# Reordering of the attention pipeline step across the tensor, scalar and vector engines, with the value projection moved one step later

A Trainium2 kernel in raw Bass, reviewed for correctness before it was run.

## The reference

~~~python
import numpy as np
import jax
import jax.numpy as jnp
def _softmax(x, axis=-1):
    return jax.nn.softmax(x, axis=axis)
def _gelu(x):
    return jax.nn.gelu(x, approximate=True)
def _silu(x):
    return jax.nn.silu(x)
def _sigmoid(x):
    return jax.nn.sigmoid(x)
def _layernorm(x, axis=-1, eps=1e-05):
    m = jnp.mean(x, axis=axis, keepdims=True)
    v = jnp.var(x, axis=axis, keepdims=True)
    return (x - m) / jnp.sqrt(v + eps)
def _scatter_add(tgt, idx, src, axis=0):
    return tgt.at[idx].add(src)
def _segment_sum(src, seg, n):
    return jax.ops.segment_sum(src, seg, n)
kernel_name = 'mk_flamingo_gated_d1_seqx_r4_4ac406'
def setup_inputs(seed: int=0):
    np.random.seed(seed)
    _w = jnp.asarray
    def _rec_inputs():
        import jax
        import jax.numpy as jnp
        _rk = jax.random.key(seed)
        x = -0.0002928 + 1 * jax.random.normal(jax.random.fold_in(_rk, 1), (128, 128, 256), jnp.float32)
        _lenS = 128 - jax.random.randint(jax.random.fold_in(_rk, 7), (128,), 0, max(1, 128 // 4) + 1, jnp.int32)
        _lenS2 = 128 - jax.random.randint(jax.random.fold_in(_rk, 8), (128,), 0, max(1, 128 // 4) + 1, jnp.int32)
        _ctx_1024P = jax.random.normal(jax.random.fold_in(_rk, 11), (128, 16, 256), jnp.float32)
        _ctx_1024c = jax.random.dirichlet(jax.random.fold_in(_rk, 511), 0.3 * jnp.ones((16,), jnp.float32), (128, 128))
        _ctx_1024t = jnp.einsum('bsk,bkd->bsd', _ctx_1024c, _ctx_1024P)
        _ctx_1024t = _ctx_1024t * jax.lax.rsqrt(jnp.mean(jnp.square(_ctx_1024t)) + 1e-12) * 0.953939
        ctx_1024 = -1.39393e-06 + 0.999914 * (_ctx_1024t + 0.3 * jax.random.normal(jax.random.fold_in(_rk, 611), (128, 128, 256), jnp.float32))
        fside_Bx16xSxS2_0 = 9.80324e-05 + 1.00009 * jax.random.normal(jax.random.fold_in(_rk, 12), (128, 16, 128, 128), jnp.float32)
        _g = jax.random.normal(jax.random.fold_in(_rk, 9001), (2, 1), jnp.float32)
        _g = jnp.sign(_g) * jnp.maximum(jnp.abs(_g), 1.0) + (_g == 0) * 1.0
        g_xattn = _g[0]
        g_ffn = _g[1]
        return (x, ctx_1024, fside_Bx16xSxS2_0, g_xattn, g_ffn)
    x, ctx_1024, fside_Bx16xSxS2_0, g_xattn, g_ffn = _rec_inputs()
    def _L0_xattn_setup():
        import jax, jax.numpy as jnp
        import numpy as np
        HIDDEN = 256
        HEADS = 16
        D = HIDDEN // HEADS
        RANK = 8
        ALPHA = 16.0
        SCALING = ALPHA / RANK
        SCALE = D ** (-0.5)
        def _lora_proj(x, W, b, A, B):
            base = jnp.einsum('bsh,oh->bso', x, W) + b
            low = jnp.einsum('bsh,rh->bsr', x, A)
            return base + SCALING * jnp.einsum('bsr,or->bso', low, B)
        key = jax.random.key(seed)
        ks = jax.random.split(key, 20)
        Bt, S = (2, 512)
        inp = {'q': jax.random.normal(ks[0], (Bt, S, HIDDEN), dtype=jnp.float32), 'k': jax.random.normal(ks[1], (Bt, S, HIDDEN), dtype=jnp.float32), 'v': jax.random.normal(ks[2], (Bt, S, HIDDEN), dtype=jnp.float32), 'attn_bias': jax.random.normal(ks[3], (Bt, HEADS, S, S), dtype=jnp.float32)}
        sd = HIDDEN ** (-0.5)
        for i, name in enumerate(['q', 'k', 'v']):
            base = 4 + 4 * i
            inp[f'W{name}'] = jax.random.normal(ks[base + 0], (HIDDEN, HIDDEN), dtype=jnp.float32) * sd
            inp[f'b{name}'] = jnp.zeros((HIDDEN,), dtype=jnp.float32)
            inp[f'A{name}'] = jax.random.normal(ks[base + 1], (RANK, HIDDEN), dtype=jnp.float32) * sd
            inp[f'B{name}'] = jnp.zeros((HIDDEN, RANK), dtype=jnp.float32)
        return inp
    _L0_xattn_all = _L0_xattn_setup()
    _L0_xattn_in = {k: v for k, v in _L0_xattn_all.items() if k in ('Wq', 'bq', 'Aq', 'Bq', 'Wk', 'bk', 'Ak', 'Bk', 'Wv', 'bv', 'Av', 'Bv')}
    del _L0_xattn_all
    def _L0_ffn_setup():
        import jax, jax.numpy as jnp
        import numpy as np
        H = 256
        I = 256
        E = 8
        key = jax.random.key(seed)
        ks = jax.random.split(key, 8)
        s = 0.02
        x = jax.random.normal(ks[0], (4, 512, H), dtype=jnp.float32)
        Wg = jax.random.normal(ks[1], (H, E), dtype=jnp.float32) * s
        bg = jnp.zeros((E,), dtype=jnp.float32)
        W1 = jax.random.normal(ks[2], (E, H, I), dtype=jnp.float32) * s
        b1 = jnp.zeros((E, I), dtype=jnp.float32)
        W2 = jax.random.normal(ks[3], (E, I, H), dtype=jnp.float32) * s
        b2 = jnp.zeros((E, H), dtype=jnp.float32)
        return {'x': x, 'Wg': Wg, 'bg': bg, 'W1': W1, 'b1': b1, 'W2': W2, 'b2': b2}
    _L0_ffn_all = _L0_ffn_setup()
    _L0_ffn_in = {k: v for k, v in _L0_ffn_all.items() if k in ('Wg', 'bg', 'W1', 'b1', 'W2', 'b2')}
    del _L0_ffn_all
    return {'x': x, 'ctx_1024': ctx_1024, 'fside_Bx16xSxS2_0': fside_Bx16xSxS2_0, 'g_xattn': g_xattn, 'g_ffn': g_ffn, 'L0_xattn_Wq': _L0_xattn_in['Wq'], 'L0_xattn_bq': _L0_xattn_in['bq'], 'L0_xattn_Aq': _L0_xattn_in['Aq'], 'L0_xattn_Bq': _L0_xattn_in['Bq'], 'L0_xattn_Wk': _L0_xattn_in['Wk'], 'L0_xattn_bk': _L0_xattn_in['bk'], 'L0_xattn_Ak': _L0_xattn_in['Ak'], 'L0_xattn_Bk': _L0_xattn_in['Bk'], 'L0_xattn_Wv': _L0_xattn_in['Wv'], 'L0_xattn_bv': _L0_xattn_in['bv'], 'L0_xattn_Av': _L0_xattn_in['Av'], 'L0_xattn_Bv': _L0_xattn_in['Bv'], 'L0_ffn_Wg': _L0_ffn_in['Wg'], 'L0_ffn_bg': _L0_ffn_in['bg'], 'L0_ffn_W1': _L0_ffn_in['W1'], 'L0_ffn_b1': _L0_ffn_in['b1'], 'L0_ffn_W2': _L0_ffn_in['W2'], 'L0_ffn_b2': _L0_ffn_in['b2']}
def reference(x, ctx_1024, fside_Bx16xSxS2_0, g_xattn, g_ffn, L0_xattn_Wq, L0_xattn_bq, L0_xattn_Aq, L0_xattn_Bq, L0_xattn_Wk, L0_xattn_bk, L0_xattn_Ak, L0_xattn_Bk, L0_xattn_Wv, L0_xattn_bv, L0_xattn_Av, L0_xattn_Bv, L0_ffn_Wg, L0_ffn_bg, L0_ffn_W1, L0_ffn_b1, L0_ffn_W2, L0_ffn_b2):
    import jax
    import jax.numpy as jnp
    def _L0_xattn_ref(q, k, v, attn_bias, Wq, bq, Aq, Bq, Wk, bk, Ak, Bk, Wv, bv, Av, Bv):
        import jax, jax.numpy as jnp
        import numpy as np
        HIDDEN = 256
        HEADS = 16
        D = HIDDEN // HEADS
        RANK = 8
        ALPHA = 16.0
        SCALING = ALPHA / RANK
        SCALE = D ** (-0.5)
        def _lora_proj(x, W, b, A, B):
            base = jnp.einsum('bsh,oh->bso', x, W) + b
            low = jnp.einsum('bsh,rh->bsr', x, A)
            return base + SCALING * jnp.einsum('bsr,or->bso', low, B)
        Bt, S, _ = q.shape
        qh = _lora_proj(q, Wq, bq, Aq, Bq).reshape(Bt, S, HEADS, D)
        kh = _lora_proj(k, Wk, bk, Ak, Bk).reshape(Bt, S, HEADS, D)
        vh = _lora_proj(v, Wv, bv, Av, Bv).reshape(Bt, S, HEADS, D)
        scores = jnp.einsum('bqhd,bkhd->bhqk', qh * SCALE, kh) + attn_bias
        p = jax.nn.softmax(scores, axis=-1)
        out = jnp.einsum('bhqk,bkhd->bqhd', p, vh)
        return out.reshape(Bt, S, HEADS * D)
    def _L0_ffn_ref(x, Wg, bg, W1, b1, W2, b2):
        import jax, jax.numpy as jnp
        import numpy as np
        H = 256
        I = 256
        E = 8
        B, S, Hd = x.shape
        xf = x.reshape(-1, Hd)
        logits = xf @ Wg + bg
        gates = jax.nn.softmax(logits, axis=-1)
        idx = jnp.argmax(gates, axis=-1)
        h = jax.nn.gelu(jnp.einsum('th,ehi->tei', xf, W1) + b1, approximate=False)
        y = jnp.einsum('tei,eih->teh', h, W2) + b2
        out = jnp.take_along_axis(y, idx[:, None, None], axis=1)[:, 0, :]
        return out.reshape(B, S, Hd)
    x = x + jnp.tanh(g_xattn[0]) * _L0_xattn_ref(_layernorm(x, axis=-1), ctx_1024, ctx_1024, fside_Bx16xSxS2_0, L0_xattn_Wq, L0_xattn_bq, L0_xattn_Aq, L0_xattn_Bq, L0_xattn_Wk, L0_xattn_bk, L0_xattn_Ak, L0_xattn_Bk, L0_xattn_Wv, L0_xattn_bv, L0_xattn_Av, L0_xattn_Bv)
    x = x + jnp.tanh(g_ffn[0]) * _L0_ffn_ref(_layernorm(x, axis=-1), L0_ffn_Wg, L0_ffn_bg, L0_ffn_W1, L0_ffn_b1, L0_ffn_W2, L0_ffn_b2)
    return x
_drawn_inputs = setup_inputs
def setup_inputs(seed=0):
    import zlib
    import numpy as np
    out = dict(_drawn_inputs(seed))
    spreads = {'L0_xattn_bq': (0.0, 0.1),
     'L0_xattn_Bq': (0.0, 0.1),
     'L0_xattn_bk': (0.0, 0.8),
     'L0_xattn_Bk': (0.0, 0.1),
     'L0_xattn_bv': (0.0, 0.1),
     'L0_xattn_Bv': (0.0, 0.1),
     'L0_ffn_bg': (0.0, 0.1),
     'L0_ffn_b1': (0.0, 0.539),
     'L0_ffn_b2': (0.0, 0.1)}
    factors = {}
    for name, (base, spread) in spreads.items():
        noise = np.random.default_rng([zlib.crc32(name.encode()), seed]).standard_normal(out[name].shape)
        drawn = base * np.exp(spread * noise) if base else spread * noise
        out[name] = jnp.asarray(drawn.astype(out[name].dtype))
    for name, factor in factors.items():
        out[name] = (out[name] * factor).astype(out[name].dtype)
    return out
~~~

## The kernel before

This version passed the check below.

Parts that the change does not touch are left out, as marked.

~~~python
from contextlib import ExitStack
import concourse.bass as bass
from concourse import mybir
F32 = mybir.dt.float32
I32 = mybir.dt.int32
BF16 = mybir.dt.bfloat16
ALU = mybir.AluOpType
ACT = mybir.ActivationFunctionType
AX = mybir.AxisListType
P = 128
N = 128
HID = 256
KC = HID // P
HEADS = 16
D = HID // HEADS
RANK = 8
LORA = 16.0 / RANK
EXPERTS = 8
EPS = 1e-5
TOKENS = N * P
U = 8
FT = 256
HALVES = FT // P
TILES = 72
FU = 8
NO_TOKEN = 1 << 20
LIST = EXPERTS * TOKENS + TILES * FT
CELL = 32
STRIP = 32
STRIPS = P // STRIP
C_ID, C_TRI, C_ONE, C_IOTA, C_BASE = 0, 128, 256, 384, 416
C_HALF = 448
C_ODD, C_EVEN = 449, 450
C_END = 451
R_M, R_J, R_J256 = 0, EXPERTS * (TOKENS // FT), EXPERTS * (TOKENS // FT) + TILES * EXPERTS
R_END = R_J256 + TILES
class At:
# ... lines 38 to 44 left out
    def per(self, m, mul=1, add=0):
        v = (self.k // m) * mul + add
        return self.i * (self.width // m * mul) + v
    def minus(self, lag):
        return At(self.i, self.k - lag, self.width)
    def reached(self, least):
# ... lines 51 to 60 left out
def flamingo_block(nc, x, ctx_in, bias, g_xattn, g_ffn, wqT, bq, aq, bqT, wkT, bk, ak, bkT, wvT, bv, av, bvT,
                   wg, bg, w1, w2, b2, consts, row_consts, ids_const, out):
    ctx = ExitStack()
    with ctx:
        def sb(name, shape, dt=F32):
            return ctx.enter_context(nc.sbuf_tensor(name, shape, dt))
        def sem(name):
            return ctx.enter_context(nc.semaphore(name))
        x2_dram = nc.dram_tensor("x2_dram", (TOKENS, HID), F32, kind="Internal").ap()
        list_dram = nc.dram_tensor("list_dram", (LIST, 1), I32, kind="Internal").ap()
# ... lines 71 to 80 left out
        W = {w: sb(f"w{w}", [P, KC, HID]) for w in "qkv"}
        A = {w: sb(f"a{w}", [RANK, HID]) for w in "qkv"}
        B = {w: sb(f"b{w}", [RANK, HID]) for w in "qkv"}
# ... lines 84 to 98 left out
        XT = sb("XT", [P, 2, 2 * KC, 2 * P])
        QT = sb("QT", [P, 2, KC, 2 * P])
        KT = sb("KT", [P, 2, KC, 2, 2, P])
        V = sb("V", [P, 8, HEADS, CELL])
        PT = sb("PT", [P, 2, HEADS * P])
        OT = sb("OT", [P, HEADS // 4 * P])
# ... lines 105 to 111 left out
        L = sb("L", [P, 4, EXPERTS])
        lmax, key, pick = sb("lmax", [P, 4]), sb("key", [P, 4, EXPERTS]), sb("pick", [P, 4])
        OH = sb("OH", [P, 4, EXPERTS])
        CNT = sb("CNT", [P, 5, EXPERTS])
# ... lines 116 to 141 left out
        bank = [ctx.enter_context(nc.psum_tensor(f"bank{i}", [P, 512], F32)) for i in range(8)]
# ... lines 143 to 161 left out
        tr_ready, pt_ready = sem("tr_ready"), sem("pt_ready")
        o_ready, y_ok = sem("o_ready"), sem("y_ok")
        ot_ready, ot_evac = sem("ot_ready"), sem("ot_evac")
        rden_ok, x2_ok = sem("rden_ok"), sem("x2_ok")
        x2_out = [sem(f"x2_out{i}") for i in range(2)]
        x2t_ready, x2t_evac = sem("x2t_ready"), sem("x2t_evac")
        l_ok, lmax_ok, lt_ok, key_ok, pick_ok, oh_ok, cnt0_ok, cnt_ok = (
            sem(t) for t in ("l_ok", "lmax_ok", "lt_ok", "key_ok", "pick_ok", "oh_ok", "cnt0_ok", "cnt_ok"))
# ... lines 170 to 182 left out
        SETUP_DMAS = 20
        SETUP_OPS = 13
# ... lines 185 to 189 left out
        LOOP = (2, N // U - 1)
        FIRST, LAST = -6, N + 9
        FLOOP = (1, TILES // FU - 1)
        FFIRST, FLAST = -5, TILES + 1
        block = ctx.enter_context(nc.Block())
        def seq(i, k, lag):
            t = At(i, k - lag, U)
            if isinstance(i, int) and not 0 <= i * U + k - lag < N:
                return None
            return t
        def tile(i, k, lag):
            t = At(i, k - lag, FU)
            if isinstance(i, int) and not 0 <= i * FU + k - lag < TILES:
                return None
            return t
        def norms_at(i, k):
            which = [n for n, lag in enumerate((-5, 2)) if seq(i, k, lag)]
            return (which[0], which[-1] + 1) if which else None
        @block.sync
        def _(sp):
# ... lines 210 to 229 left out
            sp.wait_ge(s_bv, 4)
            sp.dma_start(bv_rows[0:3, :], bv_parts[:].rearrange("o p h -> o (p h)")).then_inc(bv_in, 16)
            def step(i, k):
                t = seq(i, k, -6)
                if t:
                    if t.reached(4):
                        sp.wait_ge(xt_ready, t.n(1, -3))
                        sp.nop(nofuse=True)
                    sp.dma_start(ctx_sb[:, t.slot(4), :], ctx_seq[t.n()]).then_inc(ctx_inn[t.slot(4)], 16)
                done = seq(i, k, 2)
                if done:
                    sp.wait_ge(x2_ok, done.n(1, 1))
                    sp.nop(nofuse=True)
                    sp.dma_start(x2_seq[done.n()], x2[:, done.slot(2), :]).then_inc(x2_out[done.slot(2)], 16)
                if t:
                    if t.reached(8):
                        if not done:
                            sp.wait_ge(x2_ok, t.n(1, -7))
                            sp.nop(nofuse=True)
                        sp.wait_ge(xn_ok, t.n(1, -7))
                        sp.nop(nofuse=True)
                    sp.dma_start(x_sb[:, t.slot(8), :], x_seq[t.n()]).then_inc(x_in[t.slot(8)], 16)
                t = seq(i, k, -3)
                if t:
                    if t.reached(4):
                        sp.wait_ge(tr_ready, t.n(4, -12))
                        sp.nop(nofuse=True)
                    for h in range(0, HEADS, 8):
                        sp.dma_start(sc[:, t.slot(4), h * P:(h + 8) * P].rearrange("p (h k) -> p h k", h=8),
# ... lines 259 to 263 left out
            def fstep(i, k):
                t = tile(i, k, -5)
                if t:
                    if t.reached(8):
                        sp.wait_ge(og_out[t.slot(2)], t.per(2, 16 * HALVES, -48 * HALVES))
                        sp.nop(nofuse=True)
                    b = sp.value_load(tile_b[0:1, bass.ds(t.n(), 1)], min_val=0, max_val=LIST - FT)
                    sp.dma_start(ids[:, t.slot(8), :],
# ... lines 272 to 274 left out
                if t:
                    if t.reached(4):
                        sp.wait_ge(y_ready, t.n(1, -3))
                        sp.nop(nofuse=True)
                    e = sp.value_load(tile_e[0:1, bass.ds(t.n(), 1)], min_val=0, max_val=EXPERTS - 1)
                    sp.dma_start(w1_sb[:, t.slot(4)], w1[e]).then_inc(w1_in[t.slot(4)], 16)
# ... lines 281 to 286 left out
        def _(pool):
            nc.gpsimd.memset(empty[:], NO_TOKEN).then_inc(s_setg, 1)
            nc.gpsimd.memset(V[:], 1.0).then_inc(s_setg, 1)
            nc.gpsimd.memset(bv_rows[:], 0.0).then_inc(s_setg, 1)
            pool.wait_ge(s_setd, SETUP_OPS)
            pool.wait_ge(s_list0, 16)
# ... lines 293 to 297 left out
            def step(i, k):
                t = seq(i, k, 10)
                if t:
                    pool.wait_ge(slot_ok, t.per(4, 1, 1))
                    pool.nop(nofuse=True)
                    g, j = t.k // 4 % 2, t.slot(4)
                    nc.gpsimd.indirect_dma_start(
                        list_dram, bass.IndirectOffsetOnAxis(ap=slot_i[:, g, j:j + 1], axis=0),
                        ids4_i[:, g, j:j + 1], None).then_inc(ids_out[g], 16)
                cur = seq(i, k, 0)
                if cur:
                    subtract_max(cur, 0)
                    subtract_max(cur, 1)
                norms = norms_at(i, k)
                if norms:
                    a, b = norms
                    here = At(i, k, U)
                    pool.wait_ge(ve_ok, here.n(1, 6))
                    if seq(i, k, -4):
                        pool.wait_ge(xn_ok, here.n(1, 5))
                    if seq(i, k, 3):
                        pool.wait_ge(xn2_ok, here.n(1, -2))
                    nc.gpsimd.tensor_tensor(rs[:, a:b, 0], ve[:, a:b, 0], minus_half.broadcast_to([P, b - a]),
                                            ALU.pow).then_inc(rs_ok, 1)
# ... lines 322 to 324 left out
            def fstep(i, k):
                t = tile(i, k, -3)
                if t:
                    pool.wait_ge(idc_ok, t.n(1, 1))
                    if t.reached(8):
                        pool.wait_ge(og_ok, t.n(1, -7))
                    pool.nop(nofuse=True)
                    for a in range(HALVES):
                        nc.gpsimd.indirect_dma_start(
# ... lines 334 to 337 left out
                if t:
                    pool.wait_ge(og_ok, t.n(1, 1))
                    pool.nop(nofuse=True)
                    for a in range(HALVES):
                        nc.gpsimd.indirect_dma_start(
                            out_rows, bass.IndirectOffsetOnAxis(ap=ids[:, t.slot(8), a:a + 1], axis=0),
                            og[:, t.slot(2), a, :], None, bounds_check=TOKENS - 1, oob_is_err=False
                        ).then_inc(og_out[t.slot(2)], 16)
                t = tile(i, k, -2)
# ... lines 347 to 350 left out
            run_steps(pool, FFIRST, FLAST, FU, FLOOP, fstep)
        @block.tensor
        def _(pe):
            mm = nc.tensor.matmul
            pe.wait_ge(s_set, 16 * SETUP_DMAS)
            for n, w in enumerate("qkv"):
                for c in range(KC):
                    ins = mm(bank[n][:, c * HID:(c + 1) * HID], A[w][:, c * P:(c + 1) * P], B[w][:],
                             start=True, stop=True)
            ins.then_inc(s_setp, 1)
            pe.wait_ge(s_setd, SETUP_OPS)
            pe.wait_ge(bv_in, 16)
            def scores(t):
                pair, sq = t.k // 2 % 2, t.slot(2)
                if sq == 0:
                    pe.wait_ge(q_evac, t.per(2, 1, 1))
                    pe.wait_ge(k_evac, t.per(2, 1, 1))
                if t.reached(1):
                    pe.wait_ge(s_used, t.n(4))
                for c in range(KC):
                    for j in range(STRIPS):
                        rows = slice(STRIP * j, STRIP * j + STRIP)
                        ins = mm(b_s[j][:, 2 * P * c:2 * P * c + 2 * P], QT[rows, pair, c, P * sq:P * sq + P],
                                 KT[rows, pair, c, sq].rearrange("p e k -> p (e k)"), start=True, stop=True,
                                 tile_position=(STRIP * j, 0))
                        if c == KC - 1:
                            ins.then_inc(s_ready, 1)
            def turn(t, q):
                if q % 2 == 0:
                    pe.wait_ge(sub_ok, t.n(2, q // 2 + 1))
                if q >= 2 or t.reached(1):
                    pe.wait_ge(pt_ready, t.n(4, q - 1))
                for h in range(4):
                    o = 512 * q + P * h
                    ins = nc.tensor.transpose(b_t[q % 2][:, P * h:P * h + P], sc[:, t.slot(4), o:o + P], ident)
                ins.then_inc(tr_ready, 1)
            def step(i, k):
                nxt, late, cur, prev, fin, old, gate = (seq(i, k, lag) for lag in (-4, -2, 0, 1, 2, 3, 4))
                was_nxt, was_late, was_gate, was_grp = (seq(i, k, lag) for lag in (-3, -1, 5, 6))
                if cur:
                    pe.wait_ge(v_evac, nxt.n() if nxt else N)
                    if gate:
                        pe.wait_ge(x2t_evac, gate.n(1, 1))
                    scores(cur)
                if prev:
                    turn(prev, 0)
                    turn(prev, 1)
                if was_nxt and was_nxt.slot(2) == 1:
                    pe.wait_ge(q_evac, was_nxt.per(2, 1, 1))
                if was_late and was_late.slot(2) == 0:
                    pe.wait_ge(k_evac, was_late.per(2, 1, 1))
                if fin:
                    pe.wait_ge(pt_ready, fin.n(4, 4))
                    if fin.reached(1):
                        pe.wait_ge(ot_evac, fin.n())
                    pe.wait_ge(xt_evac, nxt.n() if nxt else N)
                    for h in range(HEADS):
                        j = h % 4
                        ins = mm(b_x[CELL * j:CELL * j + CELL, P * (h // 4):P * (h // 4) + P],
                                 V[:, fin.slot(8), h, :], PT[:, fin.slot(2), P * h:P * h + P],
                                 start=True, stop=True, tile_position=(0, CELL * j))
                    ins.then_inc(ot_ready, 1)
                if old:
                    pe.wait_ge(xn2_ok, old.n(1, 1))
                    if cur:
                        pe.wait_ge(s_used, cur.n(4, 2))
                    else:
                        pe.wait_ge(s_used, 4 * N)
                        pe.wait_ge(x2t_evac, old.n())
                    for c in range(KC):
                        ins = nc.tensor.transpose(b_x2[:, c * P:c * P + P],
                                                  xn2[:, old.slot(2), c * P:c * P + P], ident)
                    ins.then_inc(x2t_ready, 1)
                ins = None
                grp = seq(i, k, 5)
                if old:
                    pe.wait_ge(x2_ok, old.n())
                elif was_gate:
                    pe.wait_ge(l_ok, was_gate.n(1, 1))
                if fin:
                    pe.wait_ge(ot_evac, fin.n(1, 1))
                    for g in range(HEADS // 4):
                        ins = nc.tensor.transpose(b_o[:, P * g:P * g + P], OT[:, P * g:P * g + P], ident)
                if gate:
                    pe.wait_ge(x2t_evac, gate.n(1, 1))
                    for c in range(KC):
                        ins = mm(log_ps, x2T[:, gate.slot(2), c, :], wg_sb[:, c, :],
                                 start=(c == 0), stop=(c == KC - 1))
                if grp and grp.slot(4) == 3:
                    pe.wait_ge(cnt_ok, grp.per(4, 4, 4))
                    mm(pos_ps, tri, OH[:], start=True, stop=False)
                    ins = mm(pos_ps, ones, CNT[:, 0:4, :], start=False, stop=True)
                if ins:
                    ins.then_inc(o_ready, 1)
                if nxt:
                    pair, tok = nxt.k // 2 % 2, P * nxt.slot(2)
                    pe.wait_ge(xn_ok, nxt.n(1, 1))
                    pe.wait_ge(ctx_inn[nxt.slot(4)], nxt.per(4, 16, 16))
                    if nxt.reached(1):
                        pe.wait_ge(xt_evac, nxt.n())
                    if fin:
                        pe.wait_ge(ot_evac, fin.n(1, 1))
                    for c in range(KC):
                        nc.tensor.transpose(b_x[:, c * P:c * P + P],
                                            xn[:, nxt.slot(2), c * P:c * P + P], ident)
                    for c in range(KC):
                        ins = nc.tensor.transpose(b_x[:, (KC + c) * P:(KC + c) * P + P],
                                                  ctx_sb[:, nxt.slot(4), c * P:c * P + P], ident)
                    ins.then_inc(xt_ready, 1)
                if prev:
                    turn(prev, 2)
                    turn(prev, 3)
                if nxt:
                    pe.wait_ge(xt_evac, nxt.n(1, 1))
                    if cur:
                        pe.wait_ge(s_used, cur.n(4, 1))
                    elif nxt.reached(1):
                        pe.wait_ge(v_evac, nxt.n())
                    mm(b_v[:, 0:HID], top3[:], bv_rows[:], start=True, stop=False)
                    for c in range(KC):
                        ins = mm(b_v[:, 0:HID], XT[:, pair, KC + c, tok:tok + P], W["v"][:, c, :],
                                 start=False, stop=(c == KC - 1))
                    ins.then_inc(v_ready, 1)
                if nxt and nxt.slot(2) == 1:
                    for o in range(KC):
                        for c in range(KC):
                            ins = mm(b_x[:, 256 * o:256 * o + 256], W["q"][:, c, o * P:o * P + P],
                                     XT[:, pair, c, :], start=(c == 0), stop=(c == KC - 1))
                    ins.then_inc(q_ready, 1)
                if late and late.slot(2) == 0:
                    pair = late.k // 2 % 2
                    pe.wait_ge(xt_evac, nxt.n(1, 1) if nxt else N)
                    if fin:
                        pe.wait_ge(ot_evac, fin.n(1, 1))
                    for o in range(KC):
                        for c in range(KC):
                            ins = mm(b_x[:, 256 * o:256 * o + 256], W["k"][:, c, o * P:o * P + P],
                                     XT[:, pair, KC + c, :], start=(c == 0), stop=(c == KC - 1))
                    ins.then_inc(k_ready, 1)
            run_steps(pe, FIRST, LAST, U, LOOP, step)
            pe.wait_ge(pos_ok, N // 4)
            mm(b_o[:, 0:EXPERTS], ones, CNT[:, 4, :], start=True, stop=True).then_inc(c_ready, 1)
            def fstep(i, k):
                t = tile(i, k, 0)
                if t:
# ... lines 496 to 499 left out
                    for o in range(KC):
                        for c in range(KC):
                            ins = mm(bank[2 + t.slot(2)][:, FT * o:FT * o + FT],
                                     w1_sb[:, t.slot(4), c * HID + o * P:c * HID + o * P + P],
                                     xgT[:, t.slot(2), c, :], start=(c == 0), stop=(c == KC - 1))
                    ins.then_inc(h_ready, 1)
                t = tile(i, k, -1)
                if t:
# ... lines 508 to 510 left out
                    for c in range(KC):
                        for a in range(HALVES):
                            o = c * FT + a * P
                            ins = nc.tensor.transpose(bank[t.slot(2)][:, o:o + P],
                                                      xgn[:, t.slot(2), a, c * P:c * P + P], ident)
                    ins.then_inc(gt_ready, 1)
                t = tile(i, k, 1)
                if t:
# ... lines 519 to 522 left out
                    for a in range(HALVES):
                        y_half = bank[6 + t.slot(2)][:, HID * a:HID * a + HID]
                        mm(y_half, ones[0:1, :], b2_sb[:, t.slot(4), :], start=True, stop=False)
                        for c in range(KC):
                            ins = mm(y_half, hT[:, t.slot(2), c, a * P:a * P + P],
                                     w2_sb[:, t.slot(4), c * HID:c * HID + HID], start=False, stop=(c == KC - 1))
                    ins.then_inc(y_ready, 1)
            run_steps(pe, FFIRST, FLAST, FU, FLOOP, fstep)
        @block.scalar
        def _(act):
            act.wait_ge(s_set, 16 * SETUP_DMAS)
            nc.scalar.activation(tg[:], g_raw[:], ACT.Tanh).then_inc(s_seta, 1)
            act.wait_ge(s_setd, SETUP_OPS)
            act.wait_ge(s_setg, 2)
            def queries(t):
                pair = t.k // 2 % 2
                act.wait_ge(q_ready, t.per(2, 1, 1))
                if t.reached(4):
                    act.wait_ge(s_ready, t.n(4, -8))
                for o in range(KC):
                    ins = nc.scalar.activation(QT[:, pair, o, :], b_x[:, 256 * o:256 * o + 256],
                                               ACT.Identity, bias=bq_col[:, o:o + 1])
                ins.then_inc(q_evac, 1)
            def keys(t):
                pair = t.k // 2 % 2
                act.wait_ge(k_ready, t.per(2, 1, 1))
                if t.reached(4):
                    act.wait_ge(s_ready, t.n(4, -8))
                for o in range(KC):
                    for e in range(2):
                        ins = nc.scalar.activation(
                            KT[:, pair, o, :, e, :], b_x[:, 256 * o:256 * o + 256].rearrange("p (s k) -> p s k", s=2),
                            ACT.Identity, bias=bk_half[:, e, o:o + 1], scale=half_rows[e])
                ins.then_inc(k_evac, 1)
            def normalise(t, n, at, rows, dst, done, turned):
                act.wait_ge(shift_ok, at)
                if t.reached(2):
                    act.wait_ge(turned, t.n(1, -1))
                nc.scalar.activation(dst[:, t.slot(2), :], rows, ACT.Identity, bias=shift[:, n, :],
                                     scale=rs[:, n, :]).then_inc(done, 1)
            def probs(t, q):
                act.wait_ge(tr_ready, t.n(4, q + 1))
                if q == 0 and t.reached(2):
                    act.wait_ge(ot_ready, t.n(1, -1))
                nc.scalar.activation(PT[:, t.slot(2), 512 * q:512 * q + 512], b_t[q % 2][:],
                                     ACT.Exp).then_inc(pt_ready, 1)
            def step(i, k):
                nxt, late, prev, fin, old = (seq(i, k, lag) for lag in (-4, -2, 1, 2, 3))
                if prev:
                    probs(prev, 0)
                    probs(prev, 1)
                if old:
                    normalise(old, 1, At(i, k, U).n(1, 5), x2[:, old.slot(2), :], xn2, xn2_ok, x2t_ready)
                if nxt:
                    normalise(nxt, 0, At(i, k, U).n(1, 5), x_sb[:, nxt.slot(8), :], xn, xn_ok, xt_ready)
                if fin:
                    act.wait_ge(ot_ready, fin.n(1, 1))
                    if fin.reached(1):
                        act.wait_ge(o_ready, fin.n())
                    nc.scalar.copy(OT[:], b_x[:]).then_inc(ot_evac, 1)
                if old:
                    act.wait_ge(x2t_ready, old.n(1, 1))
                    if old.reached(2):
                        act.wait_ge(o_ready, old.n(1, 1))
                    nc.scalar.copy(x2T[:, old.slot(2)], b_x2[:, 0:HID].rearrange("p (c t) -> p c t", t=P)
                                   ).then_inc(x2t_evac, 1)
                if nxt:
                    pair, tok = nxt.k // 2 % 2, P * nxt.slot(2)
                    act.wait_ge(xt_ready, nxt.n(1, 1))
                    if nxt.reached(4):
                        act.wait_ge(q_ready, nxt.per(2, 1, -1))
                        act.wait_ge(k_ready, nxt.per(2, 1, -1))
                    nc.scalar.copy(XT[:, pair, :, tok:tok + P],
                                   b_x[:].rearrange("p (c t) -> p c t", t=P)).then_inc(xt_evac, 1)
                if prev:
                    probs(prev, 2)
                if nxt:
                    act.wait_ge(v_ready, nxt.n(1, 1))
                    if nxt.reached(8):
                        act.wait_ge(ot_ready, nxt.n(1, -7))
                    nc.scalar.copy(V[:, nxt.slot(8), :, 0:D],
                                   b_v[:, 0:HID].rearrange("p (h d) -> p h d", d=D)).then_inc(v_evac, 1)
                if prev:
                    probs(prev, 3)
                if nxt and nxt.slot(2) == 1:
                    queries(nxt.minus(1))
                if late and late.slot(2) == 0:
                    keys(late)
            run_steps(act, FIRST, LAST, U, LOOP, step)
            def fstep(i, k):
                t = tile(i, k, 0)
                if t:
                    act.wait_ge(h_ready, t.n(1, 1))
                    if t.reached(2):
                        act.wait_ge(y_ready, t.n(1, -1))
                    for o in range(KC):
                        ins = nc.scalar.activation(hT[:, t.slot(2), o, :],
                                                   bank[2 + t.slot(2)][:, FT * o:FT * o + FT], ACT.Gelu,
                                                   bias=w1_sb[:, t.slot(4), KC * HID + o:KC * HID + o + 1])
                    ins.then_inc(h_ok, 1)
                t = tile(i, k, -1)
                if t:
                    act.wait_ge(gt_ready, t.n(1, 1))
                    if t.reached(2):
                        act.wait_ge(h_ready, t.n(1, -1))
                    nc.scalar.copy(xgT[:, t.slot(2)], bank[t.slot(2)][:].rearrange("p (c t) -> p c t", t=FT)
                                   ).then_inc(gt_evac, 1)
            run_steps(act, FFIRST, FLAST, FU, FLOOP, fstep)
        @block.vector
        def _(dve):
# ... lines 633 to 644 left out
            nc.vector.tensor_scalar(bv_row[:], bv_row[:], tg[0:1, 0:1], None, ALU.mult).then_inc(s_setd, 1)
            nc.vector.memset(top3[:], 0.0).then_inc(s_setd, 1)
            for e in range(2):
                nc.vector.tensor_scalar(bk_half[:, e, :], bk_col[:], half_rows[e], None, ALU.mult).then_inc(s_setd, 1)
            dve.wait_ge(s_setd, 12)
            nc.vector.memset(top3[0:3, :], 1.0).then_inc(s_setd, 1)
            dve.wait_ge(s_setd, SETUP_OPS)
            nc.vector.tensor_copy(bv_parts[:, 0, :], bv_row[:]).then_inc(s_bv, 1)
# ... lines 653 to 658 left out
            def row_apply(src, dst, mv, rs, rs_s, done, at, free=None):
# ... lines 660 to 662 left out
                nc.vector.tensor_scalar(dst, src, mv[:, 0:1], rs, ALU.subtract, ALU.mult).then_inc(done, 1)
            def add_bias(t, q):
                if q == 0:
                    dve.wait_ge(bias_in[t.slot(4)], t.per(4, 32, 32))
                dve.wait_ge(s_ready, t.n(4, q + 1))
                s = sc[:, t.slot(4), 512 * q:512 * q + 512]
                nc.vector.tensor_tensor(s, b_s[q][:], s, ALU.add).then_inc(s_used, 1)
            def row_max(t, h):
                dve.wait_ge(s_used, t.n(4, 2 * h + 2))
                if h == 0 and t.reached(2):
                    dve.wait_ge(sub_ok, t.n(2, -2))
                nc.vector.tensor_reduce(
                    negmax[:, t.slot(2), 8 * h:8 * h + 8],
                    sc[:, t.slot(4), 1024 * h:1024 * h + 1024].rearrange("p (h k) -> p h k", h=8),
                    AX.X, ALU.max, negate=True).then_inc(max_ok, 1)
            def stats(t, n):
                if t and n == 0:
                    dve.wait_ge(x_in[t.slot(8)], t.per(8, 16, 16))
                    nc.vector.bn_stats(st[:, 0, :], x_sb[:, t.slot(8), :]).then_inc(st_ok[0], 1)
                if t and n == 1:
                    dve.wait_ge(x2_ok, t.n(1, 1))
                    nc.vector.bn_stats(st[:, 1, :], x2[:, t.slot(2), :]).then_inc(st_ok[1], 1)
            def aggregate(t, n):
                if t:
                    dve.wait_ge(st_ok[n], t.n(1, 1))
                    dve.nop(nofuse=True)
                    nc.vector.bn_aggr(mv[:, n, :], st[:, n, :]).then_inc(mv_ok[n], 1)
            def pick_experts(t):
# ... lines 691 to 712 left out
                dve.wait_ge(pos_ok, g)
                nc.vector.tensor_tensor(where[:], where[:], OH[:], ALU.mult).then_inc(where_ok, 1)
                dve.wait_ge(where_ok, g)
                nc.vector.tensor_reduce(slot_f[:], where[:], AX.X, ALU.add).then_inc(slotf_ok, 1)
                dve.wait_ge(slotf_ok, g)
                if t.reached(11):
                    dve.wait_ge(ids_out[t.k // 4 % 2], t.per(8, 64))
                if t.reached(7):
                    dve.wait_ge(ids4_next, t.per(4))
                nc.vector.tensor_copy(ids4_i[:, t.k // 4 % 2, :], ids4[:]).then_inc(ids4_ok, 1)
                nc.vector.tensor_copy(slot_i[:, t.k // 4 % 2, :], slot_f[:]).then_inc(slot_ok, 1)
                dve.wait_ge(ids4_ok, g)
                nc.vector.tensor_scalar(ids4[:], ids4[:], float(4 * P), None, ALU.add).then_inc(ids4_next, 1)
            def step(i, k):
                cur, done, gate, ahead = seq(i, k, 0), seq(i, k, 2), seq(i, k, 4), seq(i, k, -5)
                grp, was_grp = seq(i, k, 5), seq(i, k, 6)
                here = At(i, k, U)
                if grp and grp.slot(4) == 3:
                    pick_experts(grp)
                if was_grp and was_grp.slot(4) == 3:
                    list_slots(was_grp)
                if cur:
                    add_bias(cur, 0)
                norms = norms_at(i, k - 1)
                if norms:
                    a, b = norms
                    dve.wait_ge(rs_ok, here.n(1, 5))
                    nc.vector.scalar_tensor_tensor(out=shift[:, a:b, 0], in0=mv[:, a:b, 0], scalar=-1.0,
                                                   in1=rs[:, a:b, 0], op0=ALU.mult, op1=ALU.mult).then_inc(shift_ok, 1)
                if cur:
                    add_bias(cur, 1)
                    row_max(cur, 0)
                    add_bias(cur, 2)
                    add_bias(cur, 3)
                    row_max(cur, 1)
                if here.reached(2) and (gate or done or grp):
                    dve.wait_ge(o_ready, here.n(1, -1))
                    if gate:
                        if gate.slot(4) == 0 and gate.reached(4):
                            dve.wait_ge(oh_ok, gate.per(4))
                        nc.vector.tensor_tensor(L[:, gate.slot(4), :], log_ps, bg_all[:], ALU.add).then_inc(l_ok, 1)
                    if grp and grp.slot(4) == 3:
                        nc.vector.tensor_tensor(where[:], pos_ps, ebase, ALU.add).then_inc(pos_ok, 1)
                    if done:
                        nc.vector.reciprocal(rden[:], o_ps[:, :, D]).then_inc(rden_ok, 1)
                        stats(ahead, 0)
                        dve.wait_ge(rden_ok, done.n(1, 1))
                        y = o_ps[:, :, 0:D]
                        nc.vector.tensor_tensor(y, y, rden[:].unsqueeze(2).broadcast_to([P, HEADS, D]),
                                                ALU.mult).then_inc(y_ok, 1)
                        aggregate(ahead, 0)
                        dve.wait_ge(y_ok, done.n(1, 1))
                        if done.reached(2):
                            dve.wait_ge(x2_out[done.slot(2)], done.per(2, 16))
                            dve.wait_ge(xn2_ok, done.n(1, -1))
                        nc.vector.tensor_tensor(x2[:, done.slot(2), :].rearrange("p (h d) -> p h d", d=D), y,
                                                x_sb[:, done.slot(8), :].rearrange("p (h d) -> p h d", d=D),
# ... lines 770 to 789 left out
            M = TOKENS // FT
# ... lines 791 to 809 left out
            def fstep(i, k):
                t = tile(i, k, -1)
                if t:
                    for a in range(HALVES):
                        row_apply(xg[:, t.slot(8), a, :], xgn[:, t.slot(2), a, :], mvg[:, a, :], rsg[:, a:a + 1],
                                  rsg_ok, xgn_ok, t.n(1, 1),
                                  (gt_ready, t.n(1, -1)) if a == 0 and t.reached(2) else None)
                t = tile(i, k, 2)
                if t:
# ... lines 819 to 826 left out
                if t:
# ... lines 828 to 830 left out
                    for a in range(HALVES):
                        dve.wait_ge(stg_ok, t.n(HALVES, a + 1))
                        dve.nop(nofuse=True)
                        nc.vector.bn_aggr(mvg[:, a, :], stg[:, a, :]).then_inc(mvg_ok, 1)
                    dve.wait_ge(mvg_ok, t.n(HALVES, HALVES))
# ... lines 836 to 844 left out
def kernel(**inputs):
# ... lines 846 to 858 left out
    for w in "qkv":
        wt, b, bt = a[f"L0_xattn_W{w}"].T, a[f"L0_xattn_b{w}"], a[f"L0_xattn_B{w}"].T
        if w != "v":
            wt, b, bt = strips(wt), np.ascontiguousarray(strips(b).reshape(KC, P).T), strips(bt)
        b = b.reshape(1, HID) if w == "v" else b
        arrays[f"w{w}T"], arrays[f"b{w}"], arrays[f"b{w}T"] = chunks(wt), b, np.ascontiguousarray(bt)
        arrays[f"a{w}"] = a[f"L0_xattn_A{w}"]
# ... lines 866 to 879 left out
    c[:, C_IOTA:C_IOTA + 32] = np.tile(np.arange(EXPERTS), 4)
    c[:, C_BASE:C_BASE + 32] = np.tile(np.arange(EXPERTS) * TOKENS, 4)
    r = np.zeros((1, R_END), np.float32)
    r[0, R_M:R_J] = np.tile(np.arange(TOKENS // FT) * FT, EXPERTS)
# ... lines 884 to 886 left out
    arrays["ids_const"] = (np.arange(P)[:, None] + P * np.arange(4)[None, :]).astype(np.float32)
    nc = bacc.Bacc("TRN2", target_bir_lowering=False, num_devices=1)
    order = ["x", "ctx_in", "bias", "g_xattn", "g_ffn", "wqT", "bq", "aq", "bqT", "wkT", "bk", "ak", "bkT",
             "wvT", "bv", "av", "bvT", "wg", "bg", "w1", "w2", "b2", "consts", "row_consts", "ids_const"]
    aps = [nc.dram_tensor(f"in_{n}", arrays[n].shape, mybir.dt.from_np(arrays[n].dtype), kind="ExternalInput").ap()
           for n in order]
    out = nc.dram_tensor("out_0", (N, P, HID), F32, kind="ExternalOutput").ap()
# ... lines 894 to 897 left out
~~~

## The change

The change reshuffles each software-pipelined attention step so that the tensor and scalar engines wait on each other less. The value projection runs one step after its sequence is transposed (`val`, lag -3) and sits between the two halves of the probability transposes. The transposes of the second layernorm's rows move to after the output transposes and the next input's transposes. The scalar engine's work is put in the same order, and the vector engine computes `shift` before its first bias add so that the normalised rows are ready sooner.

~~~diff
--- before.py
+++ after.py
@@ -384,46 +384,48 @@
                     o = 512 * q + P * h
                     ins = nc.tensor.transpose(b_t[q % 2][:, P * h:P * h + P], sc[:, t.slot(4), o:o + P], ident)
                 ins.then_inc(tr_ready, 1)
             def step(i, k):
-                nxt, late, cur, prev, fin, old, gate = (seq(i, k, lag) for lag in (-4, -2, 0, 1, 2, 3, 4))
-                was_nxt, was_late, was_gate, was_grp = (seq(i, k, lag) for lag in (-3, -1, 5, 6))
+                nxt, val, late, cur, prev, fin, old, gate, grp = (
+                    seq(i, k, lag) for lag in (-4, -3, -2, 0, 1, 2, 3, 4, 5))
+                was_nxt, was_late, was_gate = (seq(i, k, lag) for lag in (-3, -1, 5))
                 if cur:
-                    pe.wait_ge(v_evac, nxt.n() if nxt else N)
+                    pe.wait_ge(v_evac, val.n() if val else N)
                     if gate:
                         pe.wait_ge(x2t_evac, gate.n(1, 1))
                     scores(cur)
-                if prev:
-                    turn(prev, 0)
-                    turn(prev, 1)
                 if was_nxt and was_nxt.slot(2) == 1:
                     pe.wait_ge(q_evac, was_nxt.per(2, 1, 1))
                 if was_late and was_late.slot(2) == 0:
                     pe.wait_ge(k_evac, was_late.per(2, 1, 1))
                 if fin:
                     pe.wait_ge(pt_ready, fin.n(4, 4))
-                    if fin.reached(1):
-                        pe.wait_ge(ot_evac, fin.n())
                     pe.wait_ge(xt_evac, nxt.n() if nxt else N)
                     for h in range(HEADS):
                         j = h % 4
                         ins = mm(b_x[CELL * j:CELL * j + CELL, P * (h // 4):P * (h // 4) + P],
                                  V[:, fin.slot(8), h, :], PT[:, fin.slot(2), P * h:P * h + P],
                                  start=True, stop=True, tile_position=(0, CELL * j))
                     ins.then_inc(ot_ready, 1)
-                if old:
-                    pe.wait_ge(xn2_ok, old.n(1, 1))
+                if prev:
+                    turn(prev, 0)
+                    turn(prev, 1)
+                if val:
+                    pair, tok = val.k // 2 % 2, P * val.slot(2)
+                    pe.wait_ge(xt_evac, val.n(1, 1))
                     if cur:
-                        pe.wait_ge(s_used, cur.n(4, 2))
-                    else:
-                        pe.wait_ge(s_used, 4 * N)
-                        pe.wait_ge(x2t_evac, old.n())
+                        pe.wait_ge(s_used, cur.n(4, 1))
+                    elif val.reached(1):
+                        pe.wait_ge(v_evac, val.n())
+                    mm(b_v[:, 0:HID], top3[:], bv_rows[:], start=True, stop=False)
                     for c in range(KC):
-                        ins = nc.tensor.transpose(b_x2[:, c * P:c * P + P],
-                                                  xn2[:, old.slot(2), c * P:c * P + P], ident)
-                    ins.then_inc(x2t_ready, 1)
+                        ins = mm(b_v[:, 0:HID], XT[:, pair, KC + c, tok:tok + P], W["v"][:, c, :],
+                                 start=False, stop=(c == KC - 1))
+                    ins.then_inc(v_ready, 1)
+                if prev:
+                    turn(prev, 2)
+                    turn(prev, 3)
                 ins = None
-                grp = seq(i, k, 5)
                 if old:
                     pe.wait_ge(x2_ok, old.n())
                 elif was_gate:
                     pe.wait_ge(l_ok, was_gate.n(1, 1))
@@ -442,9 +444,8 @@
                     ins = mm(pos_ps, ones, CNT[:, 0:4, :], start=False, stop=True)
                 if ins:
                     ins.then_inc(o_ready, 1)
                 if nxt:
-                    pair, tok = nxt.k // 2 % 2, P * nxt.slot(2)
                     pe.wait_ge(xn_ok, nxt.n(1, 1))
                     pe.wait_ge(ctx_inn[nxt.slot(4)], nxt.per(4, 16, 16))
                     if nxt.reached(1):
                         pe.wait_ge(xt_evac, nxt.n())
@@ -456,23 +457,22 @@
                     for c in range(KC):
                         ins = nc.tensor.transpose(b_x[:, (KC + c) * P:(KC + c) * P + P],
                                                   ctx_sb[:, nxt.slot(4), c * P:c * P + P], ident)
                     ins.then_inc(xt_ready, 1)
-                if prev:
-                    turn(prev, 2)
-                    turn(prev, 3)
-                if nxt:
+                if old:
+                    pe.wait_ge(xn2_ok, old.n(1, 1))
+                    if cur:
+                        pe.wait_ge(s_used, cur.n(4, 2))
+                    else:
+                        pe.wait_ge(s_used, 4 * N)
+                        pe.wait_ge(x2t_evac, old.n())
+                    for c in range(KC):
+                        ins = nc.tensor.transpose(b_x2[:, c * P:c * P + P],
+                                                  xn2[:, old.slot(2), c * P:c * P + P], ident)
+                    ins.then_inc(x2t_ready, 1)
+                if nxt and nxt.slot(2) == 1:
+                    pair = nxt.k // 2 % 2
                     pe.wait_ge(xt_evac, nxt.n(1, 1))
-                    if cur:
-                        pe.wait_ge(s_used, cur.n(4, 1))
-                    elif nxt.reached(1):
-                        pe.wait_ge(v_evac, nxt.n())
-                    mm(b_v[:, 0:HID], top3[:], bv_rows[:], start=True, stop=False)
-                    for c in range(KC):
-                        ins = mm(b_v[:, 0:HID], XT[:, pair, KC + c, tok:tok + P], W["v"][:, c, :],
-                                 start=False, stop=(c == KC - 1))
-                    ins.then_inc(v_ready, 1)
-                if nxt and nxt.slot(2) == 1:
                     for o in range(KC):
                         for c in range(KC):
                             ins = mm(b_x[:, 256 * o:256 * o + 256], W["q"][:, c, o * P:o * P + P],
                                      XT[:, pair, c, :], start=(c == 0), stop=(c == KC - 1))
@@ -566,12 +566,9 @@
                     act.wait_ge(ot_ready, t.n(1, -1))
                 nc.scalar.activation(PT[:, t.slot(2), 512 * q:512 * q + 512], b_t[q % 2][:],
                                      ACT.Exp).then_inc(pt_ready, 1)
             def step(i, k):
-                nxt, late, prev, fin, old = (seq(i, k, lag) for lag in (-4, -2, 1, 2, 3))
-                if prev:
-                    probs(prev, 0)
-                    probs(prev, 1)
+                nxt, val, late, prev, fin, old = (seq(i, k, lag) for lag in (-4, -3, -2, 1, 2, 3))
                 if old:
                     normalise(old, 1, At(i, k, U).n(1, 5), x2[:, old.slot(2), :], xn2, xn2_ok, x2t_ready)
                 if nxt:
                     normalise(nxt, 0, At(i, k, U).n(1, 5), x_sb[:, nxt.slot(8), :], xn, xn_ok, xt_ready)
@@ -579,32 +576,34 @@
                     act.wait_ge(ot_ready, fin.n(1, 1))
                     if fin.reached(1):
                         act.wait_ge(o_ready, fin.n())
                     nc.scalar.copy(OT[:], b_x[:]).then_inc(ot_evac, 1)
-                if old:
-                    act.wait_ge(x2t_ready, old.n(1, 1))
-                    if old.reached(2):
-                        act.wait_ge(o_ready, old.n(1, 1))
-                    nc.scalar.copy(x2T[:, old.slot(2)], b_x2[:, 0:HID].rearrange("p (c t) -> p c t", t=P)
-                                   ).then_inc(x2t_evac, 1)
+                if prev:
+                    probs(prev, 0)
+                    probs(prev, 1)
+                if val:
+                    act.wait_ge(v_ready, val.n(1, 1))
+                    if val.reached(8):
+                        act.wait_ge(ot_ready, val.n(1, -7))
+                    nc.scalar.copy(V[:, val.slot(8), :, 0:D],
+                                   b_v[:, 0:HID].rearrange("p (h d) -> p h d", d=D)).then_inc(v_evac, 1)
+                if prev:
+                    probs(prev, 2)
+                    probs(prev, 3)
                 if nxt:
                     pair, tok = nxt.k // 2 % 2, P * nxt.slot(2)
                     act.wait_ge(xt_ready, nxt.n(1, 1))
                     if nxt.reached(4):
                         act.wait_ge(q_ready, nxt.per(2, 1, -1))
                         act.wait_ge(k_ready, nxt.per(2, 1, -1))
                     nc.scalar.copy(XT[:, pair, :, tok:tok + P],
                                    b_x[:].rearrange("p (c t) -> p c t", t=P)).then_inc(xt_evac, 1)
-                if prev:
-                    probs(prev, 2)
-                if nxt:
-                    act.wait_ge(v_ready, nxt.n(1, 1))
-                    if nxt.reached(8):
-                        act.wait_ge(ot_ready, nxt.n(1, -7))
-                    nc.scalar.copy(V[:, nxt.slot(8), :, 0:D],
-                                   b_v[:, 0:HID].rearrange("p (h d) -> p h d", d=D)).then_inc(v_evac, 1)
-                if prev:
-                    probs(prev, 3)
+                if old:
+                    act.wait_ge(x2t_ready, old.n(1, 1))
+                    if old.reached(2):
+                        act.wait_ge(o_ready, old.n(1, 1))
+                    nc.scalar.copy(x2T[:, old.slot(2)], b_x2[:, 0:HID].rearrange("p (c t) -> p c t", t=P)
+                                   ).then_inc(x2t_evac, 1)
                 if nxt and nxt.slot(2) == 1:
                     queries(nxt.minus(1))
                 if late and late.slot(2) == 0:
                     keys(late)
@@ -730,17 +729,16 @@
                 if grp and grp.slot(4) == 3:
                     pick_experts(grp)
                 if was_grp and was_grp.slot(4) == 3:
                     list_slots(was_grp)
-                if cur:
-                    add_bias(cur, 0)
                 norms = norms_at(i, k - 1)
                 if norms:
                     a, b = norms
                     dve.wait_ge(rs_ok, here.n(1, 5))
                     nc.vector.scalar_tensor_tensor(out=shift[:, a:b, 0], in0=mv[:, a:b, 0], scalar=-1.0,
                                                    in1=rs[:, a:b, 0], op0=ALU.mult, op1=ALU.mult).then_inc(shift_ok, 1)
                 if cur:
+                    add_bias(cur, 0)
                     add_bias(cur, 1)
                     row_max(cur, 0)
                     add_bias(cur, 2)
                     add_bias(cur, 3)
~~~

## The check

The check is the build for the chip, then a run in the instruction-level simulator with its race detector on. The run must end, and the outputs must be finite and agree with the reference within bounds. The ways it can end:

A. it passes
B. a data race: two accesses to the same memory (SBUF, PSUM or DRAM) that nothing orders, a PSUM bank conflict among them
C. a semaphore race: a wait that different increments can meet, or an increment or clear that is not ordered with a wait and can change what the wait sees
D. deadlock or hang: instructions wait on each other for ever, whether the build finds the cycle, the simulator stops, or the run times out
E. NaN or inf turns up in an output or on the way
F. wrong values: finite, but they differ from the reference by more than the check allows
G. a read of memory that was never written or still holds another tile's data, or an access out of bounds
H. the build refuses the kernel: no space, an operand or instruction that the hardware rules do not allow, or a check of the builder such as low-precision accumulation
I. the chip stops the program with an error

## The review, before the run

Notation: at step s, nxt=s+4, val=s+3, cur=s, prev=s-1, fin=s-2, old=s-3, gate=s-4; N=128. `t.n(a,b)` is read as a·index+b, which fits every visible use.

**Deadlock.** On the tensor engine, step s now runs scores, attention output, turns 0/1, V, turns 2/3, `b_o` group, `b_x` transposes, x2 transposes, Q/K. The scalar engine runs the two normalises, OT copy, probs 0/1, V copy, probs 2/3, XT copy, x2T copy, Q/K. Every wait names an earlier item of the same step or an earlier step. The V matmul waits for `s_used` ≥ 4s+1; that comes from `add_bias(cur, 0)`, now behind `shift`, which needs only `rs_ok` from Pool step s-1. No cycle found.

**`b_v` (guards imply it shares `b_s[0]`).** Scores wait for `v_evac` ≥ s+3, which covers the previous step's val=s+2. The tail waits for N. Safe.

**XT reuse.** The copy of nxt overwrites sequence s, whose V matmul ran at step s-3. The K matmul of that pair follows V in program order, and the copy waits for `k_ready`. Safe.

**`b_x`.** The dropped `ot_evac` wait was already met at step s-1 by `fin.n(1, 1)`. The `q_evac`, `k_evac` and `xt_evac` guards remain. Safe.

**V, PT, xn2, x2T, rs, shift.** Slots and counts still fit: `ot_ready` ≥ val-7 for V, and `o_ready` ≥ old+1 for x2T. Layouts, dtypes and numerics are unchanged.

**`b_o` with `log_ps` and `pos_ps`.** This is the least trusted place. The tensor engine fills `b_o` for fin at step s. The vector engine then reads `log_ps`, takes the reciprocal, scales `o_ps` in place and adds into `x2`. Before step s+1 overwrites any of it, that work must be finished.

The explicit guard is `pe.wait_ge(x2_ok, old.n())`. It is one short: `b_o` last held sequence s-3, but the guard asks only for x2 of s-4. The old code was covered because `pe.wait_ge(xn2_ok, old.n(1, 1))` came earlier in the step. That wait implies `shift_ok` ≥ s+5, hence the vector engine's step s, hence all of its step s-1. The change moves this wait below the `b_o` group.

In most steps something else replaces it. `ot_evac` ≥ fin+1 follows the scalar engine's normalise of old, which waited for `shift_ok` ≥ s+5. `s_used` ≥ 4s+1 also covers it while cur and val exist.

At step 130 neither is there:
- cur, val, prev and fin are all None, and old=127, gate=126.
- The waits before `mm(log_ps, ...)` are `x2_ok` ≥ 127 (x2 of 126, vector step 128) and `x2t_evac` ≥ 127 (scalar step 129's x2T copy).
- Scalar step 129 waited only for `shift_ok` ≥ 134, `ot_ready`, `o_ready` and `x2t_ready`. All of these precede or ignore the vector engine's `o_ready` section of step 129.
- The `elif was_gate` wait on `l_ok` is skipped because old exists.

Meanwhile vector step 129 (gate=125, done=127) is released by `o_ready` ≥ 128. It reads `log_ps` for L, then reads and writes `o_ps`. Nothing orders these accesses with the matmul that overwrites `log_ps` for 126. That is a write-after-read race on the same bytes.

The declaration of `log_ps` is not shown, but the joint guards place it in the `b_o` bank. The matmul follows only two transposes and one x2T copy, about when the scale and x2 add would be running. The Trainium skill's PSUM page says a tensor-engine write and a vector access to one bank and quadrant collide even at different columns.

Step 131 is guarded by `l_ok` ≥ 127 and step 132 by `l_ok` ≥ 128, so only the drain step is open. Values would probably still be right, since the L read is early, so the detector is what should object.

Chances: A 0.10, B 0.81, C 0.02, D 0.03, E 0.01, F 0.01, G 0.01, H 0.005, I 0.005.

Forecast: B

## The result

The version failed with a data race.

~~~text
PsumBankConflict: PSUM bank conflict (core 0): PE WRITE(bank7) and the earlier DVE READ(bank7) both use PSUM bank 7, partitions 0-31, and nothing orders them: the earlier instruction is DVE instruction #2569 and engine PE is only synchronized with DVE instructions through #2565. Two engines may not access one 2048-byte PSUM bank within the same 32-partition quadrant at the same time, reads included and whether or not their bytes overlap (here partitions 0-127 on DVE and 0-127 on PE): the bank is one single-ported RAM per partition and the hardware does not arbitrate. On trn2 the NEFF runs to completion and NRT reports TRAINIUM_NC_ERROR_TYPE_PSUM_COLLISION (NRT_EXEC_COMPLETED_WITH_ERR, code 1004), a colliding read can return corrupted data and a colliding Activation or DVE write is mostly dropped; measured for every pairing of a PE write, an Activation read or write and a DVE read or write in one block, clean across quadrants and across banks. Order the two with a semaphore wait, or put them on different banks. (neuron-cc's scheduler fences such pairs, in a pass concourse does not run; Tile serializes the accesses to each PSUM bank.)
Prior Instruction I-9141 : DVE TensorTensor wait:S[xn2_ok]>=126 out=[dt.float32@x2_set+256:[[512, 128], [1, 256]]] in=[dt.float32@bank7_set:[[512, 128], [32, 16], [1, 16]], dt.float32@x_sb_set+1792:[[2048, 128], [1, 256]]] op=AluOpType.add  update:S[x2_ok]++1
Current Instruction I-5561 :  PE Matmult wait:S[x2t_evac]>=127 out=[dt.float32@bank7_set+20:[[512, 128], [1, 8]]] in=[dt.float32@wg_sb_set:[[16, 128], [1, 8]], dt.float32@x2T_set:[[512, 128], [1, 128]]] start_tensor_calc=True stop_tensor_calc=False tile_size=(128, 128) tile_position=(0, 0) 
~~~

## The repair

A later version passed the same check. Against the failing version:

~~~diff
--- before.py
+++ after.py
@@ -420,19 +420,19 @@
                     for c in range(KC):
                         ins = mm(b_v[:, 0:HID], XT[:, pair, KC + c, tok:tok + P], W["v"][:, c, :],
                                  start=False, stop=(c == KC - 1))
                     ins.then_inc(v_ready, 1)
                 if prev:
                     turn(prev, 2)
                     turn(prev, 3)
                 ins = None
                 if old:
-                    pe.wait_ge(x2_ok, old.n())
+                    pe.wait_ge(x2_ok, old.n(1, 1))
                 elif was_gate:
                     pe.wait_ge(l_ok, was_gate.n(1, 1))
                 if fin:
                     pe.wait_ge(ot_evac, fin.n(1, 1))
                     for g in range(HEADS // 4):
                         ins = nc.tensor.transpose(b_o[:, P * g:P * g + P], OT[:, P * g:P * g + P], ident)
                 if gate:
                     pe.wait_ge(x2t_evac, gate.n(1, 1))
                     for c in range(KC):
~~~

## Why

**The fault.** The tensor engine may write `b_o`'s bank for a new step before the vector engine has finished with it for the previous step. The guard before that group is `pe.wait_ge(x2_ok, old.n())`. With old = s-3 it asks for `x2` of sequences up to s-4, while the bank last held sequence s-3. The old version contained the same line.

What made that safe before was a wait earlier in the step, `pe.wait_ge(xn2_ok, old.n(1, 1))`. The scalar engine's `normalise` of old waits for `shift_ok` ≥ s+5. That comes from the vector engine's step s, after all of its step s-1. The change moved this wait, with the `b_x2` transposes, below the `b_o` group.

**The trip.** Both printed instructions can be counted out.
- The matmul waits `x2t_evac` ≥ 127, which is `gate.n(1, 1)` with gate = 126, so tensor step 130. It reads `x2T` slot 0 with start set and stop clear: `mm(log_ps, ...)` for c = 0.
- The add waits `xn2_ok` ≥ 126, which is `done.n(1, -1)` with done = 127, so vector step 129. Its operands fit: `x2` slot 1 and `x_sb` slot 7.

At step 130, cur, val, prev and fin are all None. Two waits remain before the matmul.
- `x2_ok` ≥ 127 is met by the add for sequence 126, in vector step 128.
- `x2t_evac` ≥ 127 is met by the scalar engine's copy in its step 129. Earlier in that step, `normalise` of 126 needed `shift_ok` ≥ 134, which is the `shift` of vector step 129.

So the tensor engine knows of the vector engine only up to that `shift`. After it come the `L` add, the reciprocal, the scaling of `o_ps` and the `x2` add, all touching bank 7. Counting these alone, `shift` lies four before the add, which fits #2565 against #2569. That reading assumes standalone waits take no number, which is not shown.

Earlier steps are covered. While cur and val exist, the V block's wait on `s_used` ≥ 4s+1 reaches vector step s. For steps 125 to 129, `ot_evac` ≥ fin+1 follows a scalar `normalise` that waited for `shift_ok` ≥ s+5.

**The reported pair.** The matmul writes columns 20 to 27. The add reads the first 16 columns of each 32-column cell. The bytes do not overlap, but both instructions use bank 7 in the same quadrants and nothing orders them, so this is a bank conflict. The `L` add in vector step 129 reads `log_ps` itself and was equally unordered with that matmul. The message does not name that pair.

**The repair.** One line changes: `pe.wait_ge(x2_ok, old.n(1, 1))`. At step 130 this needs 128 completions, so the add for sequence 127 must be done. That add is the last instruction in the printed code of vector step 129 that touches the bank, and the other three precede it on the same engine. The wait therefore orders all four with the matmul. It is a real cure, and the repaired version passed. It brings no cycle: the add needs `o_ready` ≥ 128, which the tensor engine posts in step 129.

**Not involved.** The later V projection, the order of the turns, the moved probs and the moved `add_bias(cur, 0)` do not cause the conflict. The moved V block even provides cover in the steady state. Moving the `xn2_ok` block back above the group should also close the gap, as it did in the old version; not run.

**Not settled.** The runs do not show whether the two accesses overlapped in simulated time, or whether any value would have been wrong.

## On a chip

It can do harm: the Trainium skill's PSUM page measures a tensor-engine write overlapping a vector read in one bank and quadrant as a `PSUM_COLLISION` error, mostly with wrong data for the reader, even at disjoint columns. The tool message names the same error, also for bytes that do not overlap, and says that a colliding read can return corrupted data. Whether the two overlap in time on a chip at this one drain step was not run.

## The review in hindsight

The review named the fault, the trip and the letter. The deciding step was to take the guard `pe.wait_ge(x2_ok, old.n())`, find it "one short", and ask which other wait had been covering it. It found `xn2_ok` as the old cover and saw that the change moved it below the group. It then looked for a step where neither `ot_evac` nor `s_used` stands in, and found step 130, where "cur, val, prev and fin are all None".

The tool's message agrees in detail: the matmul waits for `x2t_evac` ≥ 127 and the add is the one for done = 127. `bank7_set+20` against `bank7_set` confirms that `log_ps` shares the bank with `o_ps`, which the review had inferred from the guards.

The review put first the `L` read, which shares bytes with the matmul, while the checker reported the `x2` add at disjoint columns. The review had allowed for this with the bank rule and with its remark that the scale and `x2` add would be running then, so it is no real flaw.

## What to carry to other kernels

When a block that contains a wait is moved later in an engine's program, list what that wait ordered for everything it used to precede, not only for the block itself. A neighbouring guard may be one trip short and have been correct only because of the wait that moved. Redo the check for the fill and drain steps, where the optional blocks that carry substitute waits may be absent. Count PSUM guards by bank and quadrant, since disjoint columns of one bank still conflict within a quadrant.
